# A change to a kernel

A Trainium2 kernel in raw Bass. Each change is traced through the code before it is run; then its result is given, and at the end why.

## The inputs

From the reference program:

~~~python
kernel_name = 'mk_conv_seq_d1_conv_nhwc768_a1ea62'
~~~

The reference program's inputs, by name, type and shape:

~~~text
x: float32 [1, 48, 48, 768]
L0_conv_qkv_w: float32 [768, 2304]
L0_conv_qkv_b: float32 [2304]
L0_conv_proj_w: float32 [768, 768]
L0_conv_proj_b: float32 [768]
L0_conv_rel_pos_h: float32 [95, 64]
L0_conv_rel_pos_w: float32 [95, 64]
L0_conv_ln1_g: float32 [768]
L0_conv_ln1_b: float32 [768]
L0_conv_ln2_g: float32 [768]
L0_conv_ln2_b: float32 [768]
L0_conv_mlp_w1: float32 [768, 3072]
L0_conv_mlp_b1: float32 [3072]
L0_conv_mlp_w2: float32 [3072, 768]
L0_conv_mlp_b2: float32 [768]
~~~

## The kernel

This version passes the check below. Parts that the changes do not touch are left out, as marked.

~~~python
from contextlib import ExitStack
import concourse.bass as bass
from concourse import mybir
P = 128
GRID = 48
TOK = GRID * GRID
C = 768
NH = 12
HD = C // NH
F = 4 * C
KC = C // P
TT = TOK // P
CH = 384
NCH = TOK // CH
REL = 2 * GRID - 1
GW = 2 * REL
# ... lines 17 to 25 left out
ds = bass.ds
def wait(eng, sem, value):
    if isinstance(value, int) and value <= 0:
        return
    eng.wait_ge(sem, value)
def passed(eng, count):
    eng.sem_inc(count, 1)
class Names:
    def __init__(self, nc, ctx):
        self.nc, self.ctx = nc, ctx
    def sb(self, name, shape, dt=F32):
        return self.ctx.enter_context(self.nc.sbuf_tensor(name, shape, dt))
    def ps(self, name, shape):
        return self.ctx.enter_context(self.nc.psum_tensor(name, shape, F32))
    def sem(self, name):
        return self.ctx.enter_context(self.nc.semaphore(name))
# ... lines 42 to 52 left out
def phase_norm1(nc, io, con, scr, pp):
    with ExitStack() as ctx:
# ... lines 55 to 64 left out
        x_in = [n.sem(f"n1_x_in{i}") for i in range(2)]
# ... lines 66 to 69 left out
        raw, w_hi, w_lo = pp["raw"], pp["w_hi"], pp["w_lo"]
        with nc.Block() as block:
            @block.sync
            def _(sp):
# ... lines 74 to 91 left out
            def _(pool):
# ... lines 93 to 97 left out
            def _(v):
# ... lines 99 to 142 left out
            def _(pe):
# ... lines 144 to 157 left out
            def _(act):
# ... lines 159 to 181 left out
def phase_qkv(nc, io, con, scr, pp):
    with ExitStack() as ctx:
# ... lines 184 to 190 left out
        ps = [n.ps(f"qkv_ps{i}", [P, 512]) for i in range(3)]
        gp = [n.ps(f"rel_ps{i}", [P, 512])[:, 0:2 * GW].rearrange("p (a c) -> p a c", a=2) for i in range(3)]
        raw, w_hi, w_lo, xT_hi, xT_lo = (pp[s] for s in ("raw", "w_hi", "w_lo", "xT_hi", "xT_lo"))
        raw_in, w_hi_done, w_lo_done = pp["raw_in"], pp["w_hi_done"], pp["w_lo_done"]
# ... lines 195 to 202 left out
        UNIT = KC * CH
# ... lines 204 to 208 left out
        with nc.Block() as block:
            @block.sync
            def _(sp):
# ... lines 212 to 216 left out
                for u in range(4):
                    def store(ch, u=u):
                        for oc in range(3):
                            sp.wait_ge(lo_done, 18 * u + 3 * ch + oc + 1)
                            row = (3 * (u % 2) + oc) * P
                            dst = scr["qk"][u // 2, :, row:row + P, ds(ch * CH, CH)].rearrange("a p t -> p a t")
                            sp.dma_start(dst, parts[oc][:, :, :].bitcast(F32)).then_inc(out[oc], 16)
# ... lines 224 to 230 left out
                with sp.Fori(0, NH // 2) as i:
                    for p in range(2):
# ... lines 233 to 241 left out
                        rows = bass.AP(g.tensor, base + GRID - 1, [[GRID * GW - 1, GRID], [GW, GRID], [1, GRID]])
# ... lines 243 to 256 left out
            def _(pool):
                pool.wait_ge(q_all_out, 1)
                def load(h, p):
                    wait(pool, g_mm, (TT // 2) * (h - 1))
                    for part in range(2):
                        pool.dma_start(qst[p][part * HD:(part + 1) * HD, :].bitcast(F32),
                                       scr["qk"][0, part, ds(h * HD, HD), :]).then_inc(q_in[p], 16)
# ... lines 264 to 269 left out
            def _(pe):
                for u in range(4):
                    pe.wait_ge(w_lo_done, KC * (u + 1))
                    def product(ch, u=u):
                        for oc in range(3):
                            wait(pe, y_done, 18 * u + 3 * ch + oc - 2)
# ... lines 276 to 294 left out
                pe.wait_ge(w_lo_done, KC * 6)
# ... lines 296 to 305 left out
            def _(act):
                act.sem_inc(g_ev, RING)
                for u in range(4):
                    wait(act, mm, 18 * u)
                    act.wait_ge(raw_in, 16 * (u + 2))
                    def read_out(ch, u=u):
                        act.activation(w_hi[:, ds(((u + 1) % 2) * UNIT + ch * CH, CH)],
                                       raw[:, :, :].rearrange("p k c -> p (k c)")[:, ds(ch * CH, CH)],
                                       ACT.Copy).then_inc(w_hi_done, 1)
                        for oc in range(3):
                            tile = 18 * u + 3 * ch + oc
                            act.wait_ge(mm, tile + 1)
                            wait(act, lo_done, tile - 2)
# ... lines 319 to 328 left out
                act.wait_ge(raw_in, 16 * 6)
                act.activation(w_hi[:, UNIT:2 * UNIT], raw[:, :, :].rearrange("p k c -> p (k c)"),
                               ACT.Copy).then_inc(w_hi_done, KC)
                with act.Fori(0, NH // 2) as i:
                    for p in range(2):
                        for j in range(TT // 2):
# ... lines 335 to 337 left out
                            act.activation(gs[j % 3][:, :, :], gp[j % 3][:, :, :], ACT.Copy).then_inc(g_ev, 1)
                for s in range(3):
                    act.wait_ge(out[s], 16 * 24)
                with act.Fori(0, 2) as half:
                    for t in range(TT):
                        act.wait_ge(v_y, TT * half + t + 1 + RING)
                        act.wait_ge(v_out[t % 3], 16 * (6 * half + t // 3) + 16)
                        act.activation(vparts[t % 3][:, :, 0, :], y[t % 3][:, :].rearrange("p (h d) -> p h d", d=HD),
                                       ACT.Copy).then_inc(v_hi, 1)
            @block.vector
            def _(v):
                v.sem_inc(v_y, RING)
                for u in range(4):
                    def split(ch, u=u):
                        v.wait_ge(w_hi_done, KC * (u + 1) + ch + 1)
                        at = ds(((u + 1) % 2) * UNIT + ch * CH, CH)
                        v.tensor_tensor(w_lo[:, at], raw[:, :, :].rearrange("p k c -> p (k c)")[:, ds(ch * CH, CH)],
                                        w_hi[:, at].bitcast(F32), ALU.subtract).then_inc(w_lo_done, 1)
                        for oc in range(3):
                            tile = 18 * u + 3 * ch + oc
                            v.wait_ge(y_done, tile + 1)
                            wait(v, out[oc], 16 * (6 * u + ch))
                            v.tensor_copy(parts[oc][:, 0, :], y[oc][:, :]).then_inc(hi_done, 1)
                            v.wait_ge(hi_done, tile + 1)
                            v.tensor_tensor(parts[oc][:, 1, :], y[oc][:, :], parts[oc][:, 0, :].bitcast(F32),
                                            ALU.subtract).then_inc(lo_done, 1)
                    rounds(v, u, split)
                v.wait_ge(w_hi_done, KC * 6)
                v.tensor_tensor(w_lo[:, UNIT:2 * UNIT], raw[:, :, :].rearrange("p k c -> p (k c)"),
                                w_hi[:, UNIT:2 * UNIT].bitcast(F32), ALU.subtract).then_inc(w_lo_done, KC)
                with v.Fori(0, 2) as half:
                    for t in range(TT):
                        tile = TT * half + t
                        v.wait_ge(v_mm, tile + 1)
                        v.tensor_tensor(y[t % 3][:, :], ps[t % 3][:, 0:CH], con["v_bias"][:, ds(half * CH, CH)],
                                        ALU.add).then_inc(v_y, 1)
# ... lines 374 to 380 stand in the diff
    with ExitStack() as ctx:
        n_ = Names(nc, ctx)
# ... lines 383 to 392 left out
        sums = [n_.sb(f"sums{i}", [P, 3, 3]) for i in range(2)]
        total = [n_.sb(f"total{i}", [P, 3]) for i in range(2)]
# ... lines 395 to 400 stand in the diff
        q_in = [n_.sem(f"at_q_in{i}") for i in range(2)]
        rel_in = [n_.sem(f"at_rel_in{i}") for i in range(2)]
        k_in, sp_passed = n_.sem("at_k_in"), n_.sem("at_sp_passed")
        v_in = [n_.sem(f"at_v_in{i}") for i in range(3)]
        scored, added, biased = n_.sem("at_scored"), n_.sem("at_added"), n_.sem("at_biased")
        maxed, exped = n_.sem("at_maxed"), n_.sem("at_exped")
        turned, hi_done, lo_done = n_.sem("at_turned"), n_.sem("at_hi_done"), n_.sem("at_lo_done")
        multiplied, oT_done, folded = n_.sem("at_multiplied"), n_.sem("at_oT_done"), n_.sem("at_folded")
# ... lines 409 to 427 left out
        def none(g):
            return isinstance(g, int) and not 0 <= g < GROUPS
        with nc.Block() as block:
            @block.sync
            def _(sp):
                def load_group(g, gi, h):
# ... lines 434 to 436 left out
                    wait(sp, scored, 9 * (g - 1))
                    wait(sp, biased, 9 * (g - 1))
                    passed(sp, sp_passed)
                    for part in range(2):
                        sp.dma_start(qg[p][part * HD:(part + 1) * HD, :].bitcast(F32),
                                     scr["qk"][0, part, ds(h * HD, HD), gi * CH:(gi + 1) * CH]).then_inc(q_in[p], 16)
                    sp.dma_start(relg[p][:, :, :], scr["rel"][ds(g * CH, CH), :].rearrange("(a p) c -> p a c", p=P))\
                        .then_inc(rel_in[p], 16)
                def load_keys(h):
                    wait(sp, scored, 9 * NCH * (h - 1))
                    passed(sp, sp_passed)
                    slot = (h % 2) * 2 * TOK
                    for dup in range(2):
                        for part in range(2):
                            sp.dma_start(keys[dup * HD:(dup + 1) * HD, ds(slot + part * TOK, TOK)].bitcast(F32),
                                         scr["qk"][1, part, ds(h * HD, HD), :]).then_inc(k_in, 16)
                def load_values(h, j):
                    wait(sp, multiplied, TT * (NCH * h - 1) + 6 * (j + 1) if not isinstance(h, int) or h else 0)
                    passed(sp, sp_passed)
                    src = scr["v"][j * 6 * P:(j + 1) * 6 * P, ds(h, 1), :, :].rearrange("(t p) h a d -> p (t h) (a d)", p=P)
                    sp.dma_start(values[:, j * 6:(j + 1) * 6, :].bitcast(F32), src).then_inc(v_in[j], 16)
                def store(g, gi, h):
                    if none(g):
                        return
                    sp.wait_ge(normed, g + 1)
                    passed(sp, sp_passed)
                    dst = scr["o"][gi * CH:(gi + 1) * CH, ds(h * HD, HD)].rearrange("(a p) c -> p a c", p=P)
                    sp.dma_start(dst, o[gi % 2][:, :, :]).then_inc(o_out[gi % 2], 16)
                def head(h, more=True):
                    for gi in range(NCH):
# ... lines 467 to 469 left out
                        store(g - 2, (gi - 2) % NCH, h + (gi - 2) // NCH)
                        later = not (isinstance(h, int) and h == 0)
# ... lines 472 to 476 left out
                        if gi == 1 and more:
                            load_keys(h + 1)
                load_group(0, 0, 0)
                load_keys(0)
# ... lines 481 to 486 stand in the diff
                head(NH - 1, more=False)
                for gi in range(2):
                    store(GROUPS + gi - 2, NCH + gi - 2, NH - 1)
                for s in range(2):
                    sp.wait_ge(o_out[s], 16 * GROUPS // 2)
            @block.gpsimd
            def _(pool):
                def step(g, p, s):
                    if none(g):
                        return
                    n, qt, c = 9 * g + s, s // 3, s % 3
                    if s == 0:
                        pool.wait_ge(rel_in[p], 16 * (g // 2) + 16)
                    wait(pool, added, n - 2)
                    rows = relg[p][:, qt, c * 16:(c + 1) * 16].unsqueeze(2).to_broadcast([P, 16, GRID])
                    cols = relg[p][:, qt, GRID:2 * GRID].unsqueeze(1).to_broadcast([P, 16, GRID])
                    pool.tensor_tensor(bias[c][:, :].rearrange("p (a b) -> p a b", b=GRID), rows, cols,
                                       ALU.add).then_inc(biased, 1)
                groups(pool, step)
            @block.tensor
            def _(pe):
                def step(g, p, s):
# ... lines 509 to 513 left out
                    if not none(g):
                        wait(pe, added, n - 1)
                    if s == 5 and not none(g - 2):
                        pe.wait_ge(normed, g - 1)
                    if s == 3 and not none(g - 2):
                        pe.wait_ge(oT_done, g - 1)
                        if none(g):
                            wait(pe, added, 9 * GROUPS)
# ... lines 522 to 524 left out
                        last.then_inc(folded, 1)
# ... lines 526 to 534 left out
                    if turn:
# ... lines 536 to 538 left out
                        for kt in (2 * u, 2 * u + 1):
                            wait(pe, lo_done, TT * g2 + kt - 2)
# ... lines 541 to 545 left out
                    if product:
# ... lines 547 to 549 left out
                        if u == 0:
                            wait(pe, oT_done, g2)
                        for kt in (2 * u, 2 * u + 1):
# ... lines 553 to 556 left out
                            last.then_inc(multiplied, 1)
                groups(pe, step)
            @block.vector
            def _(v):
                def score_waits(g, p, s):
# ... lines 562 to 564 left out
                    wait(v, turned, TT * (g - 2) + 6 * (c + 1) if not none(g - 2) else 0)
                    v.wait_ge(scored, n + 1)
                    v.wait_ge(biased, n + 1)
                def step(g, p, s):
# ... lines 569 to 572 left out
                    if turn:
                        g2, p2, u = turn
                        for kt in (2 * u, 2 * u + 1):
# ... lines 576 to 578 left out
                            v.tensor_tensor(pT_lo[kt % 6][:, :], turn_ps[kt % 3][:, 0:CH],
                                            pT_hi[kt % 6][:, :].bitcast(F32), ALU.subtract).then_inc(lo_done, 1)
                    else:
                        score_waits(g, p, s)
                    if not none(g):
                        v.tensor_tensor_reduce(
# ... lines 585 to 587 left out
                            accum_out=mx[tile][:, c:c + 1]).then_inc(added, 1)
                        if c == 2:
                            v.wait_ge(added, n + 1)
                            v.tensor_reduce(nmax[tile][:, :], mx[tile][:, :], axis=AX.X, op=ALU.max,
                                            negate=True).then_inc(maxed, 1)
                    if s == 3 and not none(g - 2):
                        v.wait_ge(folded, g - 1)
                        v.wait_ge(inverted, 2 * g - 2)
                        if not none(g - 4):
# ... lines 597 to 601 left out
                    if s == 4 and not none(g - 1):
                        v.wait_ge(exped, 9 * g)
                        v.tensor_reduce(total[1 - p][:, :], sums[1 - p][:, :, :], axis=AX.X,
# ... lines 605 to 614 stand in the diff
                        for kt in (2 * u, 2 * u + 1):
# ... lines 616 to 625 stand in the diff
                        qt, c = s2 // 3, s2 % 3
                        tile = 3 * p2 + qt
                        act.wait_ge(maxed, 3 * g2 + qt + 1)
# ... lines 629 to 641 stand in the diff
        oT_lo = [n.sb(f"pr_oT_lo{i}", [P, KC * P], F32R) for i in range(2)]
        x2 = [n.sb(f"pr_x2{i}", [P, C]) for i in range(2)]
        acc = [n.sb(f"pr_acc{i}", [P, C]) for i in range(2)]
        xn = [n.sb(f"pr_xn{i}", [P, C]) for i in range(2)]
# ... lines 646 to 648 left out
        mv = [n.sb(f"pr_mv{i}", [P, 2]) for i in range(2)]
        rvar = [n.sb(f"pr_rvar{i}", [P, 1]) for i in range(2)]
        rstd = [n.sb(f"pr_rstd{i}", [P, 1]) for i in range(2)]
# ... lines 652 to 666 stand in the diff
            with eng.Fori(2, TT // 2 - 1) as i:
                for p in range(2):
                    step(2 * i + p, p)
            for t in range(TT - 2, TT):
                step(t, t % 2)
# ... lines 672 to 705 stand in the diff
                    pool.wait_ge(x_in[p], 16 * (t // 2) + 16)
                    pool.tensor_tensor(x[p][:, :], x[p][:, :], con["proj_bias"][:, :], ALU.add).then_inc(xb_done, 1)
                def step(t, p):
                    if not (isinstance(t, int) and t + 1 >= TT):
                        add_bias(t + 1, 1 - p)
                    pool.wait_ge(x2_done, t + 1)
# ... lines 712 to 717 stand in the diff
            def _(pe):
                def turn_o(t, p):
                    pe.wait_ge(o_in[p], 16 * (t // 2) + 16)
                    wait(pe, oT_lo_done, t)
                    for k in range(KC):
                        last = pe.transpose(o_ps[:, k // 3, (k % 3) * P:(k % 3 + 1) * P],
                                            o[p][:, k * P:(k + 1) * P], con["ident"][:, :])
                    last.then_inc(oT_done, 1)
                def turn_x(t, p):
                    pe.wait_ge(normed, t + 1)
                    wait(pe, y_done, t)
# ... lines 729 to 732 left out
                def step(t, p):
                    if not (isinstance(t, int) and t + 1 >= TT):
                        turn_o(t + 1, 1 - p)
                    pe.wait_ge(oT_lo_done, t + 1)
                    wait(pe, x2_done, t)
                    for nh in range(2):
                        for k in range(KC):
                            at = slice(k * P, (k + 1) * P)
                            to = slice(k * C + nh * CH, k * C + (nh + 1) * CH)
                            for q, (a, w) in enumerate(((oT_hi, w_hi), (oT_hi, w_lo), (oT_lo, w_hi))):
                                last = pe.matmul(mm_ps[:, nh, 0:CH], a[p][:, at], w[:, to],
                                                 start=(k == 0 and q == 0), stop=(k == KC - 1 and q == 2))
                    last.then_inc(mm, 1)
# ... lines 746 to 752 stand in the diff
            def _(act):
                def high(t, p):
                    act.wait_ge(oT_done, t + 1)
                    wait(act, mm, t - 1)
                    act.activation(oT_hi[p][:, :].rearrange("p (a b) -> p a b", b=CH), o_ps[:, :, 0:CH],
                                   ACT.Copy).then_inc(oT_hi_done, 1)
                def scale_shift(t, p):
                    act.wait_ge(xT_done, t + 1)
                    wait(act, split, 2 * t - 2)
                    for k in range(KC):
                        last = act.activation(y[p][:, k, :], x_ps[:, k // 3, (k % 3) * P:(k % 3 + 1) * P],
                                              ACT.Identity, scale=con["g2"][:, k:k + 1], bias=con["b2n"][:, k:k + 1])
                    last.then_inc(y_done, 1)
                def step(t, p):
                    if not (isinstance(t, int) and t + 1 >= TT):
                        high(t + 1, 1 - p)
                    if not (isinstance(t, int) and t == 0):
# ... lines 770 to 778 stand in the diff
            def _(v):
                def low(t, p):
                    v.wait_ge(oT_hi_done, t + 1)
                    v.tensor_tensor(oT_lo[p][:, :].rearrange("p (a b) -> p a b", b=CH), o_ps[:, :, 0:CH],
                                    oT_hi[p][:, :].bitcast(F32).rearrange("p (a b) -> p a b", b=CH),
                                    ALU.subtract).then_inc(oT_lo_done, 1)
                def split_tile(t, p):
                    v.wait_ge(y_done, t + 1)
                    if not (isinstance(t, int) and t < 2):
                        v.wait_ge(parts_out[p], 16 * (t // 2))
                    v.tensor_copy(parts[p][:, 0, :, :], y[p][:, :, :]).then_inc(split, 1)
                    v.wait_ge(split, 2 * t + 1)
                    v.tensor_tensor(parts[p][:, 1, :, :], y[p][:, :, :], parts[p][:, 0, :, :].bitcast(F32),
                                    ALU.subtract).then_inc(split, 1)
                def step(t, p):
                    if not (isinstance(t, int) and t + 1 >= TT):
                        low(t + 1, 1 - p)
                    v.wait_ge(mm, t + 1)
                    v.wait_ge(xb_done, t + 1)
                    wait(v, acc_done, t - 1)
                    v.tensor_tensor(x2[p][:, :].rearrange("p (a b) -> p a b", b=CH), mm_ps[:, :, 0:CH],
                                    x[p][:, :].rearrange("p (a b) -> p a b", b=CH), ALU.add).then_inc(x2_done, 1)
                    v.wait_ge(x2_done, t + 1)
                    statistics(v, x2[p], stats[p], var_step)
                    v.wait_ge(var_step, 5 * t + 2)
                    if not (isinstance(t, int) and t == 0):
                        split_tile(t - 1, 1 - p)
                    inverse_variance(v, stats[p], mv[p], rvar[p], var_step, t)
                    v.wait_ge(root, t + 1)
# ... lines 808 to 841 stand in the diff
                step(m, m)
            with eng.Fori(1, UNITS // 6 - 1) as i:
                for j in range(6):
                    step(6 * i + j, j)
            for m in range(UNITS - 6, UNITS):
                step(m, m % 6)
# ... lines 848 to 894 stand in the diff
                        for k in range(KC):
# ... lines 896 to 902 stand in the diff
                    tc, slot = j % 3, (j // 3) % 2
                    if tc == 0:
                        pe.wait_ge(split_lo[1], 3 * group_of(m, j) + 3)
                    pe.wait_ge(lo_done, 3 * m + 3)
                    for r in range(6):
                        tt, nh = r // 2, r % 2
                        wait(pe, added, 6 * m + r - 2)
                        for f in range(3):
                            to = slice(f * C + nh * CH, f * C + (nh + 1) * CH)
                            for q, (h, w) in enumerate(((h_hi, w_hi), (h_hi, w_lo), (h_lo, w_hi))):
                                last = pe.matmul(o_ps[r % 3][:, 0:CH], h[j % 2][:, f, tt * P:(tt + 1) * P],
                                                 w[1][slot][:, to], start=(f == 0 and q == 0), stop=(f == 2 and q == 2))
                        last.then_inc(o_mm, 1)
                def step(m, j):
# ... lines 917 to 923 stand in the diff
            def _(act):
                def split_piece(i, fg, slot, piece):
                    at = slice(piece * C, (piece + 1) * C)
                    act.activation(w_hi[i][slot][:, at], raw[i][:, at], ACT.Copy).then_inc(split_hi[i], 1)
                def step(m, j):
                    tc = j % 3
                    fg = group_of(m, j)
                    if tc and not last_group(m):
                        act.wait_ge(raw_in[tc - 1], 16 * (fg + 2))
                        wait(act, o_mm, 18 * fg)
                    if tc == 0:
                        act.wait_ge(b1_done, fg + 1)
                    for f in range(3):
                        if tc and not last_group(m):
                            split_piece(tc - 1, fg + 1, (j // 3 + 1) % 2, f)
                        n = 3 * m + f
                        wait(act, lo_done, n - 2)
# ... lines 941 to 950 stand in the diff
                def split_piece(i, fg, slot, piece):
                    at = slice(piece * C, (piece + 1) * C)
                    v.wait_ge(split_hi[i], 3 * fg + piece + 1)
                    v.tensor_tensor(w_lo[i][slot][:, at], raw[i][:, at], w_hi[i][slot][:, at].bitcast(F32),
# ... lines 955 to 960 stand in the diff
                        v.wait_ge(o_mm, q + 1)
                        wait(v, added, q - 17)
                        at = acc[:, 3 * tc + tt, nh * CH:(nh + 1) * CH]
                        v.tensor_tensor(at, at, o_ps[r % 3][:, 0:CH], ALU.add).then_inc(added, 1)
                def step(m, j):
                    tc = j % 3
                    fg = group_of(m, j)
                    wait(v, o_mm, 6 * (m - 1))
                    for f in range(3):
                        if tc and not last_group(m):
                            split_piece(tc - 1, fg + 1, (j // 3 + 1) % 2, f)
                        n = 3 * m + f
                        v.wait_ge(gelu, n + 1)
                        v.tensor_copy(h_hi[j % 2][:, f, :], y[f][:, :]).then_inc(hi_done, 1)
                        v.wait_ge(hi_done, n + 1)
                        v.tensor_tensor(h_lo[j % 2][:, f, :], y[f][:, :], h_hi[j % 2][:, f, :].bitcast(F32),
# ... lines 977 to 986 stand in the diff
    with ExitStack() as ctx:
        n = Names(nc, ctx)
        def dram(name, shape):
            return nc.dram_tensor(name, shape, F32, kind="Internal").ap()
        scr = {
            "qk": dram("qk_parts", (2, 2, C, TOK)),
            "v": dram("v_parts", (TOK, NH, 2, HD)),
            "g": dram("rel_products", (NH, TOK, GW)),
            "rel": dram("rel_terms", (NH * TOK, 2 * GRID)),
            "o": dram("attention_out", (TOK, C)),
            "acc": dram("x2_plus_b2", (TOK, C)),
            "xT": dram("norm2_parts", (P, 2, KC, TOK)),
        }
        con = {
# ... lines 1001 to 1007 left out
        with ExitStack() as inner:
            m = Names(nc, inner)
            pp = {
                "xT_hi": m.sb("xT_hi", [P, KC, TOK], F32R), "xT_lo": m.sb("xT_lo", [P, KC, TOK], F32R),
                "raw": m.sb("qkv_raw", [P, KC, CH]),
                "w_hi": m.sb("qkv_w_hi", [P, 2 * KC * CH], F32R), "w_lo": m.sb("qkv_w_lo", [P, 2 * KC * CH], F32R),
                "raw_in": m.sem("qkv_raw_in"), "w_hi_done": m.sem("qkv_w_hi_done"), "w_lo_done": m.sem("qkv_w_lo_done"),
# ... lines 1015 to 1024 stand in the diff
    import numpy as np
    import concourse.bacc as bacc
# ... lines 1027 to 1047 left out
    io = {name: nc.dram_tensor(f"in_{name}", a.shape, F32, kind="ExternalInput").ap() for name, a in arrays.items()}
# ... lines 1049 to 1052 left out
~~~

## The check

Each version is built for the chip and then run in the instruction-level simulator with its race detector on. The run must end, and the outputs must be finite and agree with the reference within bounds. A version can fail by a data race, a semaphore race, a deadlock, NaN or inf, wrong values, a read of memory that it has not written, or a refusal by the build. The simulator fills memory that was never written with NaN and refuses most reads of bytes that still belong to an earlier tile. The race detector takes semaphore waits and drains, with what follows from them, as order. Queue order serves between TensorE's matmuls and transposes, except in the row-tile case below; on another engine it does not order a compute instruction's write after an earlier compute instruction's read, whatever the distance. It also counts as data races, when nothing orders them, two engines on one PSUM bank and 32-partition quadrant, reads included; two matmuls from different row tiles of one tiling mode into one bank and quadrant; and two Pool instructions in which different Q7 cores both read or both write the same 16 partitions, the cores being counted from each operand's start partition. A wait on an engine's compute instruction covers its earlier compute instructions. Most reads of SBUF or PSUM bytes last written under another tensor's name are refused, padding included.

## Change 1, to the kernel above

~~~diff
--- before.py
+++ after.py
@@ -374,7 +374,7 @@
                         v.wait_ge(v_hi, tile + 1)
                         v.tensor_tensor(vparts[t % 3][:, :, 1, :], y[t % 3][:, :].rearrange("p (h d) -> p h d", d=HD),
                                         vparts[t % 3][:, :, 0, :].bitcast(F32), ALU.subtract).then_inc(v_lo, 1)
-def phase_attention(nc, con, scr):
+def phase_attention(nc, io, con, scr, nxt):
     KEYS = 2 * CH
     GROUPS = NH * NCH
     LOOP_FROM = 4
@@ -395,6 +395,7 @@
         rinv = [n_.sb(f"rinv{i}", [P, 3]) for i in range(2)]
         oT = [n_.sb(f"oT{i}", [P, CH]) for i in range(2)]
         o = [n_.sb(f"o{i}", [P, 3, HD]) for i in range(2)]
+        w_raw = n_.sb("pr_w_raw", [P, KC * C])
         score_ps = [n_.ps(f"score_ps{i}", [P, 2, 512]) for i in range(2)]
         turn_ps = [n_.ps(f"turn_ps{i}", [P, 512]) for i in range(3)]
         out_ps = n_.ps("out_ps", [P, 512])
@@ -481,6 +482,8 @@
                 load_group(1, 1, 0)
                 for j in range(3):
                     load_values(0, j)
+                sp.dma_start(w_raw[:, :], io["w_proj"].rearrange("p k c -> p (k c)"))\
+                    .then_inc(nxt["w_in"], 16)
                 head(0)
                 with sp.Fori(1, NH - 1) as h:
                     head(h)
@@ -605,10 +608,19 @@
                                         op=ALU.add).then_inc(inverted, 1)
                         v.wait_ge(inverted, 2 * g - 1)
                         v.reciprocal(rinv[1 - p][:, :], total[1 - p][:, :]).then_inc(inverted, 1)
+                    if isinstance(g, int) and g == GROUPS and s >= 3:
+                        at = slice((s - 3) * C, (s - 2) * C)
+                        v.wait_ge(nxt["w_split"], s - 2)
+                        v.tensor_tensor(nxt["w_lo"][:, at], w_raw[:, at],
+                                        nxt["w_hi"][:, at].bitcast(F32), ALU.subtract).then_inc(nxt["w_lo_done"], 1)
                 groups(v, step)
             @block.scalar
             def _(act):
                 def step(g, p, s):
+                    if s == 2 and not none(g - 2):
+                        act.wait_ge(multiplied, TT * (g - 1))
+                        wait(act, folded, g - 3)
+                        act.activation(oT[p][:, :], out_ps[:, 0:CH], ACT.Copy).then_inc(oT_done, 1)
                     turn = earlier(g, p, s, 10)
                     if turn:
                         g2, p2, u = turn
@@ -616,10 +628,6 @@
                             act.wait_ge(turned, TT * g2 + kt + 1)
                             wait(act, multiplied, TT * g2 + kt - 5)
                             act.activation(pT_hi[kt % 6][:, :], turn_ps[kt % 3][:, 0:CH], ACT.Copy).then_inc(hi_done, 1)
-                    if s == 2 and not none(g - 2):
-                        act.wait_ge(multiplied, TT * (g - 1))
-                        wait(act, folded, g - 3)
-                        act.activation(oT[p][:, :], out_ps[:, 0:CH], ACT.Copy).then_inc(oT_done, 1)
                     exp = earlier(g, p, s, 3)
                     if exp:
                         g2, p2, s2 = exp
@@ -629,13 +637,16 @@
                         at = probs[tile][:, c * KEYS:(c + 1) * KEYS]
                         act.activation(at, at, ACT.Exp, bias=nmax[tile][:, 0:1],
                                        accum_out=sums[p2][:, qt, c:c + 1]).then_inc(exped, 1)
+                    if isinstance(g, int) and g == GROUPS and s >= 3:
+                        act.wait_ge(nxt["w_in"], 16)
+                        at = slice((s - 3) * C, (s - 2) * C)
+                        act.activation(nxt["w_hi"][:, at], w_raw[:, at],
+                                       ACT.Copy).then_inc(nxt["w_split"], 1)
                 groups(act, step)
-def phase_proj(nc, io, con, scr):
+def phase_proj(nc, io, con, scr, nxt, mlp):
     with ExitStack() as ctx:
         n = Names(nc, ctx)
-        w_raw = n.sb("pr_w_raw", [P, KC * C])
-        w_hi = n.sb("pr_w_hi", [P, KC * C], F32R)
-        w_lo = n.sb("pr_w_lo", [P, KC * C], F32R)
+        w_hi, w_lo = nxt["w_hi"], nxt["w_lo"]
         o = [n.sb(f"pr_o{i}", [P, C]) for i in range(2)]
         x = [n.sb(f"pr_x{i}", [P, C]) for i in range(2)]
         oT_hi = [n.sb(f"pr_oT_hi{i}", [P, KC * P], F32R) for i in range(2)]
@@ -652,15 +663,14 @@
         o_ps = n.ps("pr_o_ps", [P, 2, 512])
         mm_ps = n.ps("pr_mm_ps", [P, 2, 512])
         x_ps = n.ps("pr_x_ps", [P, 2, 512])
-        w_in, w_split, sp_passed = n.sem("pr_w_in"), n.sem("pr_w_split"), n.sem("pr_sp_passed")
+        sp_passed = n.sem("pr_sp_passed")
         o_in = [n.sem(f"pr_o_in{i}") for i in range(2)]
         x_in = [n.sem(f"pr_x_in{i}") for i in range(2)]
         oT_done, oT_hi_done, oT_lo_done = n.sem("pr_oT_done"), n.sem("pr_oT_hi_done"), n.sem("pr_oT_lo_done")
         xb_done, mm, x2_done, acc_done = n.sem("pr_xb_done"), n.sem("pr_mm"), n.sem("pr_x2_done"), n.sem("pr_acc_done")
         var_step, root, normed = n.sem("pr_var_step"), n.sem("pr_root"), n.sem("pr_normed")
         xT_done, y_done, split = n.sem("pr_xT_done"), n.sem("pr_y_done"), n.sem("pr_split")
-        acc_out = [n.sem(f"pr_acc_out{i}") for i in range(2)]
-        parts_out = [n.sem(f"pr_parts_out{i}") for i in range(2)]
+        acc_out, parts_out = mlp["acc_out"], mlp["parts_out"]
         def tiles(eng, step):
             for t in range(4):
                 step(t, t % 2)
@@ -672,34 +682,43 @@
         with nc.Block() as block:
             @block.sync
             def _(sp):
-                def load(t, p):
+                def load_o(t, p):
                     wait(sp, oT_done, t - 1)
                     passed(sp, sp_passed)
                     sp.dma_start(o[p][:, :], scr["o"][ds(t * P, P), :]).then_inc(o_in[p], 16)
+                def load_x(t, p):
                     wait(sp, x2_done, t - 1)
                     passed(sp, sp_passed)
                     sp.dma_start(x[p][:, :], io["x"][ds(t * P, P), :]).then_inc(x_in[p], 16)
-                def step(t, p):
-                    sp.wait_ge(acc_done, t + 1)
-                    passed(sp, sp_passed)
-                    sp.dma_start(scr["acc"][ds(t * P, P), :], acc[p][:, :]).then_inc(acc_out[p], 16)
-                    if not (isinstance(t, int) and t + 2 >= TT):
-                        load(t + 2, p)
-                    if not (isinstance(t, int) and t == 0):
-                        store(t - 1, 1 - p)
                 def store(t, p):
                     sp.wait_ge(split, 2 * t + 2)
                     passed(sp, sp_passed)
                     sp.dma_start(scr["xT"][:, :, :, ds(t * P, P)], parts[p][:, :, :, :].bitcast(F32))\
                         .then_inc(parts_out[p], 16)
-                load(0, 0)
-                sp.dma_start(w_raw[:, :], io["w_proj"].rearrange("p k c -> p (k c)")).then_inc(w_in, 16)
-                load(1, 1)
+                def step(t, p):
+                    more = not (isinstance(t, int) and t + 2 >= TT)
+                    if more:
+                        load_o(t + 2, p)
+                    if not (isinstance(t, int) and t < 2):
+                        store(t - 2, p)
+                    if more:
+                        load_x(t + 2, p)
+                    if isinstance(t, int) and t == TT - 2:
+                        for s in range(2):
+                            sp.wait_ge(parts_out[s], 32)
+                        for part in range(2):
+                            sp.dma_start(mlp["xT0"][:, part, :, :].bitcast(F32),
+                                         scr["xT"][:, part, :, 0:CH]).then_inc(mlp["x_in0"], 16)
+                for t in range(2):
+                    load_o(t, t)
+                    load_x(t, t)
+                sp.dma_start(mlp["raw"][0][:, :].rearrange("p (k c) -> p k c", c=CH),
+                             io["w_up"][:, :, 0:CH]).then_inc(mlp["raw_in"][0], 16)
+                sp.dma_start(mlp["raw"][1][:, :].rearrange("p (f c) -> p f c", c=C),
+                             io["w_down"][0:CH, :].rearrange("(f p) c -> p f c", p=P)).then_inc(mlp["raw_in"][1], 16)
                 tiles(sp, step)
+                store(TT - 2, 0)
                 store(TT - 1, 1)
-                for s in range(2):
-                    sp.wait_ge(acc_out[s], 16 * TT // 2)
-                    sp.wait_ge(parts_out[s], 16 * TT // 2)
             @block.gpsimd
             def _(pool):
                 def add_bias(t, p):
@@ -712,6 +731,15 @@
                     if not (isinstance(t, int) and t < 2):
                         pool.wait_ge(acc_out[p], 16 * (t // 2))
                     pool.tensor_tensor(acc[p][:, :], x2[p][:, :], con["mlp_bias2"][:, :], ALU.add).then_inc(acc_done, 1)
+                    pool.wait_ge(acc_done, t + 1)
+                    pool.dma_start(scr["acc"][ds(t * P, P), :], acc[p][:, :]).then_inc(acc_out[p], 16)
+                    if isinstance(t, int) and 1 <= t <= 3:
+                        at = slice((t - 1) * C, t * C)
+                        for i in range(2):
+                            pool.wait_ge(mlp["split_hi"][i], t)
+                            pool.tensor_tensor(mlp["w_lo"][i][0][:, at], mlp["raw"][i][:, at],
+                                               mlp["w_hi"][i][0][:, at].bitcast(F32), ALU.subtract)\
+                                .then_inc(mlp["split_lo"][i], 1)
                 add_bias(0, 0)
                 tiles(pool, step)
             @block.tensor
@@ -746,7 +774,7 @@
                     if not (isinstance(t, int) and t == 0):
                         turn_x(t - 1, 1 - p)
                 turn_o(0, 0)
-                pe.wait_ge(w_split, 2)
+                pe.wait_ge(nxt["w_lo_done"], KC)
                 tiles(pe, step)
                 turn_x(TT - 1, 1)
             @block.scalar
@@ -770,9 +798,13 @@
                         scale_shift(t - 1, 1 - p)
                     act.wait_ge(var_step, 5 * t + 5)
                     act.activation(rstd[p][:, :], rvar[p][:, :], ACT.Sqrt).then_inc(root, 1)
+                    if isinstance(t, int) and 1 <= t <= 3:
+                        at = slice((t - 1) * C, t * C)
+                        for i in range(2):
+                            act.wait_ge(mlp["raw_in"][i], 16)
+                            act.activation(mlp["w_hi"][i][0][:, at], mlp["raw"][i][:, at],
+                                           ACT.Copy).then_inc(mlp["split_hi"][i], 1)
                 high(0, 0)
-                act.wait_ge(w_in, 16)
-                act.activation(w_hi[:, :], w_raw[:, :], ACT.Copy).then_inc(w_split, 1)
                 tiles(act, step)
                 scale_shift(TT - 1, 1)
             @block.vector
@@ -808,34 +840,31 @@
                     wait(v, xT_done, t - 1)
                     normalise(v, xn[p], x2[p], mv[p], rstd[p]).then_inc(normed, 1)
                 low(0, 0)
-                v.wait_ge(w_split, 1)
-                v.tensor_tensor(w_lo[:, :], w_raw[:, :], w_hi[:, :].bitcast(F32), ALU.subtract).then_inc(w_split, 1)
                 tiles(v, step)
                 split_tile(TT - 1, 1)
-def phase_mlp(nc, io, con, scr, out, hf):
+def phase_mlp(nc, io, con, scr, out, mlp):
     FG = F // CH
-    UNITS = 3 * FG
+    UNITS = 2 * 3 * FG
     HT = TOK // 2
     with ExitStack() as ctx:
         n_ = Names(nc, ctx)
         def sem(name):
-            return n_.sem(f"ml{hf}_{name}")
-        xT = n_.sb(f"ml{hf}_xT", [P, 2, KC, HT], F32R)
-        acc = n_.sb(f"ml{hf}_acc", [P, HT // P, C])
-        raw = [n_.sb(f"ml{hf}_raw{i}", [P, KC * CH]) for i in range(2)]
-        w_hi = [[n_.sb(f"ml{hf}_w{i}_hi{s}", [P, KC * CH], F32R) for s in range(2)] for i in range(2)]
-        w_lo = [[n_.sb(f"ml{hf}_w{i}_lo{s}", [P, KC * CH], F32R) for s in range(2)] for i in range(2)]
-        y = [n_.sb(f"ml{hf}_y{i}", [P, CH]) for i in range(3)]
-        h_hi = [n_.sb(f"ml{hf}_h_hi{i}", [P, 3, CH], F32R) for i in range(2)]
-        h_lo = [n_.sb(f"ml{hf}_h_lo{i}", [P, 3, CH], F32R) for i in range(2)]
-        h_ps = [n_.ps(f"ml{hf}_h_ps{i}", [P, 512]) for i in range(3)]
-        o_ps = [n_.ps(f"ml{hf}_o_ps{i}", [P, 512]) for i in range(3)]
-        x_in, acc_in, stored = sem("x_in"), sem("acc_in"), sem("stored")
-        raw_in = [sem(f"raw_in{i}") for i in range(2)]
-        split_hi, split_lo = [sem(f"split_hi{i}") for i in range(2)], [sem(f"split_lo{i}") for i in range(2)]
+            return n_.sem(f"ml_{name}")
+        xT = [mlp["xT0"]] + [n_.sb(f"ml_xT{i}", [P, 2, KC, CH], F32R) for i in (1, 2)]
+        acc = n_.sb(f"ml_acc", [P, HT // P, C])
+        raw = mlp["raw"]
+        w_hi, w_lo = mlp["w_hi"], mlp["w_lo"]
+        y = [n_.sb(f"ml_y{i}", [P, CH]) for i in range(3)]
+        h_hi = [n_.sb(f"ml_h_hi{i}", [P, 3, CH], F32R) for i in range(2)]
+        h_lo = [n_.sb(f"ml_h_lo{i}", [P, 3, CH], F32R) for i in range(2)]
+        h_ps = [n_.ps(f"ml_h_ps{i}", [P, 512]) for i in range(3)]
+        o_ps = [n_.ps(f"ml_o_ps{i}", [P, 512]) for i in range(3)]
+        x_in = [mlp["x_in0"], sem("x_in1"), sem("x_in2")]
+        acc_in, stored = [sem(f"acc_in{i}") for i in range(3)], sem("stored")
+        raw_in, split_hi, split_lo = mlp["raw_in"], mlp["split_hi"], mlp["split_lo"]
         h_mm, gelu, hi_done, lo_done = sem("h_mm"), sem("gelu"), sem("h_hi"), sem("h_lo")
         o_mm, added = sem("o_mm"), sem("added")
-        b1 = [n_.sb(f"ml{hf}_b1{i}", [P, 3]) for i in range(2)]
+        b1 = [n_.sb(f"ml_b1_{i}", [P, 3]) for i in range(2)]
         b1_done = sem("b1_done")
         def units(eng, step):
             for m in range(6):
@@ -848,47 +877,73 @@
         def group_of(m, j):
             return (m - j) // 3 + j // 3 if not isinstance(m, int) else m // 3
         def last_group(m):
-            return isinstance(m, int) and m // 3 == FG - 1
+            return isinstance(m, int) and m // 3 == 2 * FG - 1
+        def rows(dram, hf, tc):
+            at = hf * HT + tc * CH
+            return dram[at:at + CH, :].rearrange("(t p) c -> p t c", p=P)
         with nc.Block() as block:
             @block.sync
             def _(sp):
                 def load_raw(i, fg):
                     wait(sp, split_lo[i], 3 * fg)
                     if i == 0:
-                        src = io["w_up"][:, :, ds(fg * CH, CH)]
+                        src = io["w_up"][:, :, ds((fg % FG) * CH, CH)]
                         dst = raw[0][:, :].rearrange("p (k c) -> p k c", c=CH)
                     else:
-                        src = io["w_down"][ds(fg * CH, CH), :].rearrange("(f p) c -> p f c", p=P)
+                        src = io["w_down"][ds((fg % FG) * CH, CH), :].rearrange("(f p) c -> p f c", p=P)
                         dst = raw[1][:, :].rearrange("p (f c) -> p f c", c=C)
                     sp.dma_start(dst, src).then_inc(raw_in[i], 16)
                 def step(m, j):
-                    if j % 3 and not (isinstance(m, int) and m // 3 >= FG - 2):
+                    if j % 3 and not (isinstance(m, int) and m // 3 >= 2 * FG - 2):
                         load_raw(j % 3 - 1, group_of(m, j) + 2)
-                load_raw(0, 0)
-                for part in range(2):
-                    sp.dma_start(xT[:, part, :, :].bitcast(F32), scr["xT"][:, part, :, hf * HT:(hf + 1) * HT]).then_inc(x_in, 16)
-                load_raw(1, 0)
                 load_raw(0, 1)
                 load_raw(1, 1)
-                sp.dma_start(acc[:, :, :], scr["acc"][hf * HT:(hf + 1) * HT, :].rearrange("(t p) c -> p t c", p=P))\
-                    .then_inc(acc_in, 16)
                 units(sp, step)
-                for t in range(HT // P):
-                    sp.wait_ge(added, 6 * (UNITS - 3) + 2 * t + 2)
-                    row = hf * HT + t * P
-                    sp.dma_start(out[row:row + P, :], acc[:, t, :]).then_inc(stored, 16)
-                sp.wait_ge(stored, 16 * (HT // P))
+                for tc in range(3):
+                    sp.wait_ge(added, 6 * (UNITS - 2 + tc))
+                    sp.dma_start(rows(out, 1, tc), acc[:, 3 * tc:3 * tc + 3, :]).then_inc(stored, 16)
+                sp.wait_ge(stored, 16 * 6)
             @block.gpsimd
             def _(pool):
-                for fg in range(FG):
+                def load_tokens(hf, tc):
+                    at = hf * HT + tc * CH
+                    for part in range(2):
+                        pool.dma_start(xT[tc][:, part, :, :].bitcast(F32),
+                                       scr["xT"][:, part, :, at:at + CH]).then_inc(x_in[tc], 16)
+                def load_acc(hf, tc):
+                    pool.dma_start(acc[:, 3 * tc:3 * tc + 3, :], rows(scr["acc"], hf, tc)).then_inc(acc_in[tc], 16)
+                def copy_bias(fg):
                     wait(pool, gelu, 9 * (fg - 1))
-                    pool.tensor_copy(b1[fg % 2][:, :], con["mlp_b1"][:, 3 * fg:3 * fg + 3]).then_inc(b1_done, 1)
+                    at = 3 * (fg % FG)
+                    pool.tensor_copy(b1[fg % 2][:, :], con["mlp_b1"][:, at:at + 3]).then_inc(b1_done, 1)
+                copy_bias(0)
+                load_tokens(0, 1)
+                load_acc(0, 0)
+                load_tokens(0, 2)
+                load_acc(0, 1)
+                load_acc(0, 2)
+                for s in range(2):
+                    pool.wait_ge(mlp["parts_out"][s], 16 * TT // 2)
+                    pool.wait_ge(mlp["acc_out"][s], 16 * TT // 2)
+                for fg in range(1, FG + 1):
+                    copy_bias(fg)
+                for tc in range(3):
+                    m = 3 * (FG - 1) + tc
+                    pool.wait_ge(h_mm, 3 * m + 3)
+                    load_tokens(1, tc)
+                    pool.wait_ge(added, 6 * m + 6)
+                    pool.dma_start(rows(out, 0, tc), acc[:, 3 * tc:3 * tc + 3, :]).then_inc(stored, 16)
+                    pool.wait_ge(stored, 16 * (tc + 1))
+                    load_acc(1, tc)
+                for fg in range(FG + 1, 2 * FG):
+                    copy_bias(fg)
             @block.tensor
             def _(pe):
                 def hidden(m, j):
                     tc, slot = j % 3, (j // 3) % 2
                     if tc == 0:
                         pe.wait_ge(split_lo[0], 3 * group_of(m, j) + 3)
+                    pe.wait_ge(x_in[tc], 32 * (m // (3 * FG)) + 32)
                     for f in range(3):
                         n = 3 * m + f
                         wait(pe, gelu, n - 2)
@@ -896,7 +951,7 @@
                             w0 = k * CH + f * P
                             for q, (w, part) in enumerate(((w_hi, 0), (w_hi, 1), (w_lo, 0))):
                                 last = pe.matmul(h_ps[f][:, 0:CH], w[0][slot][:, w0:w0 + P],
-                                                 xT[:, part, k, tc * CH:(tc + 1) * CH],
+                                                 xT[tc][:, part, k, :],
                                                  start=(k == 0 and q == 0), stop=(k == KC - 1 and q == 2))
                         last.then_inc(h_mm, 1)
                 def down(m, j):
@@ -917,7 +972,6 @@
                     hidden(m, j)
                     if not (isinstance(m, int) and m == 0):
                         down(m - 1, (j - 1) % 6)
-                pe.wait_ge(x_in, 32)
                 units(pe, step)
                 down(UNITS - 1, 5)
             @block.scalar
@@ -941,10 +995,6 @@
                         act.wait_ge(h_mm, n + 1)
                         act.activation(y[f][:, :], h_ps[f][:, 0:CH], ACT.Gelu,
                                        bias=b1[(j // 3) % 2][:, f:f + 1]).then_inc(gelu, 1)
-                for i in range(2):
-                    act.wait_ge(raw_in[i], 16)
-                    for piece in range(3):
-                        split_piece(i, 0, 0, piece)
                 units(act, step)
             @block.vector
             def _(v):
@@ -955,6 +1005,7 @@
                                     ALU.subtract).then_inc(split_lo[i], 1)
                 def add_up(m, j):
                     tc = j % 3
+                    v.wait_ge(acc_in[tc], 16 * (m // (3 * FG)) + 16)
                     for r in range(6):
                         tt, nh = r // 2, r % 2
                         q = 6 * m + r
@@ -977,10 +1028,6 @@
                                         ALU.subtract).then_inc(lo_done, 1)
                     if not (isinstance(m, int) and m == 0):
                         add_up(m - 1, (j - 1) % 6)
-                for i in range(2):
-                    for piece in range(3):
-                        split_piece(i, 0, 0, piece)
-                v.wait_ge(acc_in, 16)
                 units(v, step)
                 add_up(UNITS - 1, 5)
 def build(nc, io, out):
@@ -1015,10 +1062,28 @@
             }
             phase_norm1(nc, io, con, scr, pp)
             phase_qkv(nc, io, con, scr, pp)
-        phase_attention(nc, con, scr)
-        phase_proj(nc, io, con, scr)
-        for hf in range(2):
-            phase_mlp(nc, io, con, scr, out, hf)
+        with ExitStack() as rest:
+            r = Names(nc, rest)
+            mlp = {
+                "x_in0": r.sem("ml_x_in0"),
+                "acc_out": [r.sem(f"pr_acc_out{i}") for i in range(2)],
+                "parts_out": [r.sem(f"pr_parts_out{i}") for i in range(2)],
+                "raw_in": [r.sem(f"ml_raw_in{i}") for i in range(2)],
+                "split_hi": [r.sem(f"ml_split_hi{i}") for i in range(2)],
+                "split_lo": [r.sem(f"ml_split_lo{i}") for i in range(2)],
+            }
+            proj = {
+                "w_hi": r.sb("pr_w_hi", [P, KC * C], F32R), "w_lo": r.sb("pr_w_lo", [P, KC * C], F32R),
+                "w_in": r.sem("pr_w_in"), "w_split": r.sem("pr_w_split"), "w_lo_done": r.sem("pr_w_lo_done"),
+            }
+            phase_attention(nc, io, con, scr, proj)
+            mlp["raw"] = [r.sb(f"ml_raw{i}", [P, KC * CH]) for i in range(2)]
+            second = [slice(i * KC * CH, (i + 1) * KC * CH) for i in range(2)]
+            mlp["w_hi"] = [[r.sb(f"ml_w{i}_hi", [P, KC * CH], F32R), proj["w_hi"][:, second[i]]] for i in range(2)]
+            mlp["w_lo"] = [[r.sb(f"ml_w{i}_lo", [P, KC * CH], F32R), proj["w_lo"][:, second[i]]] for i in range(2)]
+            mlp["xT0"] = r.sb("ml_xT0", [P, 2, KC, CH], F32R)
+            phase_proj(nc, io, con, scr, proj, mlp)
+            phase_mlp(nc, io, con, scr, out, mlp)
 def kernel(x, L0_conv_qkv_w, L0_conv_qkv_b, L0_conv_proj_w, L0_conv_proj_b, L0_conv_rel_pos_h, L0_conv_rel_pos_w,
            L0_conv_ln1_g, L0_conv_ln1_b, L0_conv_ln2_g, L0_conv_ln2_b, L0_conv_mlp_w1, L0_conv_mlp_b1,
            L0_conv_mlp_w2, L0_conv_mlp_b2):
~~~

### Trace

1. Hunks in diff order.
 - Attention takes `io` and `nxt`. It adds `w_raw` (18432 bytes per partition) and one sync DMA on `nxt["w_in"]`.
 - Attention Vector and Scalar split `w_proj` in six chunks at `g == GROUPS, s >= 3`. The Scalar `oT` copy moves ahead of the turn copy.
 - proj uses `nxt["w_hi"]`, `nxt["w_lo"]` and the shared semaphores `acc_out`, `parts_out`. The sync loads and stores are reordered, the final waits on both semaphores go, and the Pool queue stores `acc`.
 - proj preloads the MLP `raw`, splits it on Scalar and Pool at t = 1..3, and loads `xT0` at t = 16.
 - The MLP becomes one phase of 48 units: `xT` in three buffers, `acc_in` per third, and token, accumulator and first-half output DMAs on Pool.
 - build allocates the shared buffers. Slot 1 of the MLP weights is a slice of the proj weights.

2. Weight split in attention. Scalar does s = 3..8, chunks 0..5, after `w_in` 16. Vector waits `w_split >= s - 2`, so 1..6, and `w_lo_done` reaches 6. PE waits `nxt["w_lo_done"], KC` = 6. Each chunk is written before it is read. Closed.

3. Can the moved `oT` copy deadlock? At s = 2 Scalar waits `multiplied` TT*(g-1), all of group g-2. The turn delay is 10, so unit 8 of group g-2 was copied at s = 0. The turn at s = 2 is group g-1, u = 1. PE's turn of kt 2 and 3 waits `lo_done` of at most 18(g-1)+1, which is kt = 0, made at s = 1. PE's score wait is `added >= n - 1`, also met by earlier Vector steps. The product's delay is left out, but the s = 3 wait on `oT_done` fits a last product by s = 2. Nothing printed needs this step's turn copy first. No cycle is found.

4. proj on sync. At step t, `load_o(t+2)` needs `oT_done` t+1, `store(t-2)` needs `split` 2t-2, and `load_x(t+2)` needs `x2_done` t+1. Vector at step t runs `split_tile(t-1)`, which waits for the store of t-3, issued at sync step t-1. That step's `load_o(t+1)` needs `oT_done` t, already produced. Closed. `store(16)` and `store(17)` come after the loop.

5. Early `xT0`: columns 0..383 are tiles 0, 1, 2. Waits of 32 on both `parts_out` cover tiles 0, 2 and 1, 3. Each parity has one store in flight, since `split_tile` waits for the earlier one, so the count is unambiguous. Closed.

6. MLP preload. Scalar splits `raw` at t = 1..3 after `raw_in` 16; Pool waits `split_hi >= t` and raises `split_lo` to 3. `load_raw(i, 1)` waits `split_lo` 3. Operands are SBUF tensors, which Pool may use. Slot 1 of `w_hi` keeps the tensor name `pr_w_hi`, and its last readers are proj matmuls of the earlier block. Closed.

7. MLP middle trips. FG = 8, UNITS = 48. Sync loads groups 2..15 and stops at m//3 >= 14. At m = 21, Pool waits `h_mm` 66, reloads `xT[0]`, waits `added` 132, stores and waits `stored` 16, then reloads `acc`. PE at m = 24 waits `x_in` 64. Vector at m = 24 waits `acc_in` 32. For tc = 2, `added` 144 needs Vector step 24, whose bias group 8 was copied before this loop. Group 9 is needed only at m = 27. No cycle. Sync's stores wait for `added` 276 and so cannot satisfy Pool's `stored` waits early.

8. Are the DRAM tiles read at MLP start complete? Vector's split of 16 and 17 waited `parts_out` 128, so tiles 0..15 landed. Pool's acc steps 16 and 17 waited `acc_out` 128, likewise. The first-half loads need only tiles 0..8. Closed for DRAM.

9. What of the SBUF sources of the last stores? In proj, tiles 16 and 17 of `acc` are stored by Pool, and tiles 16 and 17 of `parts` by sync, each with only its completion semaphore. The removed lines were `sp.wait_ge(acc_out[s], 16 * TT // 2)` and the same for `parts_out`. The 144 wait now sits in MLP Pool, after `load_tokens(0, 1)`, `load_acc(0, 0)`, `load_tokens(0, 2)`, `load_acc(0, 1)` and `load_acc(0, 2)`. Meanwhile the proj `ExitStack` has released those buffers.

10. Do new buffers land there? Both phases allocate from the same base, after `xT0`, taking the context-managed allocations as a stack.
 - proj: `o` 0–6144, `x` to 12288, `oT_hi` to 18432, `oT_lo` to 24576, `x2` to 30720, `acc` 30720–36864, `xn` to 43008. Lines 646-648 then hold `y`, `parts` and `stats`. `y` (2 × 3072) and `parts` (2 × 6144) end near 61440 in either order.
 - MLP: `xT[1]` 0–18432, `xT[2]` 18432–36864, `acc` 36864–64512.
 So `load_tokens(0, 2)` writes over both proj `acc` buffers, and the three `load_acc` DMAs write over both proj `parts` buffers. Both happen before the 144 waits.

11. Does anything else order them? The `parts` stores come from sync and the overwriting loads from Pool. The Trainium skill's DMA page says that nothing orders DMAs across the engines and that the author's ordering is the completion semaphore. Engines meeting at a block's end does not show that a DMA from sync has completed. Vector's last waits reach 128, one store short on each parity. How Block ends is not printed; an implied DMA completion there would be the only cover. The passing code waited explicitly for both semaphores at that spot, so it does not rely on such cover.

12. Space. The MLP total from `xT` (55296), `acc` (27648), `raw` (18432), weights (73728), `y` (4608) and `h` (18432) is 198144 both before and after. Attention gains 36864 + 18432 = 55296. Keys 36864, probs 55296, values 9216, bias 9216, `pT` 18432 and small buffers come to about 139000, giving about 194300 plus constants. That lies under the limit of about 208 KiB if the unseen constants stay small.

13. Weighing: the weight handover, counts and half switch hold. The fault met first is the release of proj `parts` and `acc` with stores of tiles 16 and 17 pending. The MLP's opening Pool DMAs write the same bytes ahead of the waits that would order them. The forecast is a data race between a store's SBUF read and a load's SBUF write; the residual doubt is what a block's end guarantees and the exact allocation.

Verdict before the run: it fails with a data race (chance of passing: 18 in 100).

### Result

The version failed with a data race.

~~~text
RaceCondition: Single-core race (core 0)
WRITE(ml_acc) without proper synchronization with prior op READ(pr_parts0) that updates pr_parts_out0 to 144, but this WRITE only waited on pr_parts_out0 >= 128. Both are SDMA packets (numbered per (queue, engine) ring, over the whole run, in the order their producers registered them): prior is packets on HWDGE queue of SP (qSPDynamicHW) engines 0,1,2,3,4,5,6,7,8,9,10,11,12,13,14,15 (#706 on engine 0); current is packets on SWDGE queue 0 (qPoolDynamic) engines 0,1,2,3,4,5,6,7,8,9,10,11,12,13,14,15 (#47 on engine 0): different DMA queues, and nothing but a waited semaphore orders packets across [cut]
Prior Instruction I-6359 :  SP DMACopy out=[dt.float32@norm2_parts_set+2048:[[2304, 1536], [1, 1], [1, 128]]] in=[dt.float32@pr_parts0_set:[[1536, 128], [128, 12], [1, 128]]] queue=qSPDynamicHW mode=Copy oob_is_err=True cce_op=AluOpType.bypass single_packet=False ant_dge_precooked=False  update:S[pr_parts_out0]+=16
Current Instruction I-7400 :  PL DMACopy out=[dt.float32@ml_acc_set+2304:[[6912, 128], [768, 3], [1, 768]]] in=[dt.float32@x2_plus_b2_set+294912:[[768, 128], [98304, 3], [1, 768]]] queue=qPoolDynamic mode=Copy oob_is_err=True cce_op=AluOpType.bypass single_packet=False ant_dge_precooked=False  update:S[ml_acc_in1]+=16
~~~

## Trying a fix

Steps 9 to 11 found it: `ml_acc` is written by I-7400 (`ml_acc_in1`, so `load_acc(0, 1)`) over `pr_parts0`, still read by I-6359, with `pr_parts_out0` waited only to 128. The waits for 144, on both semaphore pairs, must precede Pool's first loads.

~~~diff
--- before.py
+++ after.py
@@ -917,4 +917,7 @@
                     at = 3 * (fg % FG)
                     pool.tensor_copy(b1[fg % 2][:, :], con["mlp_b1"][:, at:at + 3]).then_inc(b1_done, 1)
+                for s in range(2):
+                    pool.wait_ge(mlp["parts_out"][s], 16 * TT // 2)
+                    pool.wait_ge(mlp["acc_out"][s], 16 * TT // 2)
                 copy_bias(0)
                 load_tokens(0, 1)
@@ -923,7 +926,4 @@
                 load_acc(0, 1)
                 load_acc(0, 2)
-                for s in range(2):
-                    pool.wait_ge(mlp["parts_out"][s], 16 * TT // 2)
-                    pool.wait_ge(mlp["acc_out"][s], 16 * TT // 2)
                 for fg in range(1, FG + 1):
                     copy_bias(fg)
~~~

Each semaphore reaches 144 through nine stores already issued in proj, so the waits end without help from the MLP. They now precede every Pool load, and also `copy_bias(0)`, whose `b1_done` gates Scalar's first `y` and so Vector's first `h_hi`. No count or allocation changes. The remaining risk is a second fault in the middle trips or the half switch, which the simulator had not yet reached; recounting `x_in`, `acc_in`, `stored` and `b1_done` there finds none. Chance of passing: 86 in 100.

The patched version stopped with an error in the simulator.

~~~text
RuntimeError: Attempt to update semaphore #139 ml_x_in0 in software dma but it must start at 0 and instead its value is 32
~~~

### A second try, on top of the first

The first race is gone; another fault, hidden by it, now shows. The simulator refuses `ml_x_in0` in a software DMA: its value is 32, but must be 0. The two `xT0` loads come from sync in proj and bring it to 32; Pool's first DMA on it is `load_tokens(1, 0)`, in the half switch. The Trainium skill's DMA page asks for a dedicated semaphore that is 0 at its first DMA use. A repair must keep `ml_x_in0` on one kind of queue. Moving the `xT0` loads to Pool, with both `parts_out` waits, keeps PE's counts 32 and 64; a second semaphore would complicate PE's looped wait. `stored` mixes the queues too, Pool first and then sync; sync gets its own, counted to 48.

~~~diff
--- before.py
+++ after.py
@@ -704,10 +704,4 @@
                     if more:
                         load_x(t + 2, p)
-                    if isinstance(t, int) and t == TT - 2:
-                        for s in range(2):
-                            sp.wait_ge(parts_out[s], 32)
-                        for part in range(2):
-                            sp.dma_start(mlp["xT0"][:, part, :, :].bitcast(F32),
-                                         scr["xT"][:, part, :, 0:CH]).then_inc(mlp["x_in0"], 16)
                 for t in range(2):
                     load_o(t, t)
@@ -734,4 +728,10 @@
                     pool.wait_ge(acc_done, t + 1)
                     pool.dma_start(scr["acc"][ds(t * P, P), :], acc[p][:, :]).then_inc(acc_out[p], 16)
+                    if isinstance(t, int) and t == TT - 2:
+                        for s in range(2):
+                            pool.wait_ge(parts_out[s], 32)
+                        for part in range(2):
+                            pool.dma_start(mlp["xT0"][:, part, :, :].bitcast(F32),
+                                           scr["xT"][:, part, :, 0:CH]).then_inc(mlp["x_in0"], 16)
                     if isinstance(t, int) and 1 <= t <= 3:
                         at = slice((t - 1) * C, t * C)
@@ -862,4 +862,5 @@
         x_in = [mlp["x_in0"], sem("x_in1"), sem("x_in2")]
         acc_in, stored = [sem(f"acc_in{i}") for i in range(3)], sem("stored")
+        last_stored = sem("last_stored")
         raw_in, split_hi, split_lo = mlp["raw_in"], mlp["split_hi"], mlp["split_lo"]
         h_mm, gelu, hi_done, lo_done = sem("h_mm"), sem("gelu"), sem("h_hi"), sem("h_lo")
@@ -902,6 +903,6 @@
                 for tc in range(3):
                     sp.wait_ge(added, 6 * (UNITS - 2 + tc))
-                    sp.dma_start(rows(out, 1, tc), acc[:, 3 * tc:3 * tc + 3, :]).then_inc(stored, 16)
-                sp.wait_ge(stored, 16 * 6)
+                    sp.dma_start(rows(out, 1, tc), acc[:, 3 * tc:3 * tc + 3, :]).then_inc(last_stored, 16)
+                sp.wait_ge(last_stored, 16 * 3)
             @block.gpsimd
             def _(pool):
~~~

`ml_x_in0` is now raised only by Pool DMAs and starts at 0; PE still sees 32, then 64. At t = 16 the waits of 32 cover tiles 0 to 3, and those stores depend on no later Pool step. Pool already waits `stored` 48, and sync waits its own 48. One more semaphore is needed. The chief risk is a fault later in the second half, which no run has reached; the counts there hold when recounted. Chance of passing: 86 in 100.

The patched version passed the check.

The run confirms both patches together: the race and the refusal are gone, though the patched version was not run on a chip. In the first try, "must precede Pool's first loads" is too wide: by step 10's layout `parts` lies under `load_acc` alone, so `load_tokens(0, 1)` need not wait for that race. Moving the wait on `acc_out` ahead of the first loads and the separate `last_stored` were not tested alone and are not proven necessary. In the second try, "must keep `ml_x_in0` on one kind of queue" goes beyond the message, which asks only that the value be 0 where software DMAs begin to raise it.

## Why change 1 failed

Two rules decide the case. For bytes shared by DMAs on different queues, the Trainium skill's DMA page gives the completion semaphore as the ordering an author has. Before the change, `sp.wait_ge(parts_out[s], 16 * TT // 2)` at the end of proj protected the freed `parts` buffers.

The second fault was hidden by the first. The same page asks that a DMA semaphore be dedicated and 0 at its first DMA use, and the simulator applies this to the first software DMA on it. Before the change `x_in` was raised only by the MLP's sync DMAs, with a semaphore of its own for each half. The change let sync raise one semaphore in proj and Pool raise it again at the half switch; the waits on its counts were right, but its starting value was not.

A chip would be at risk from the race: a load landing early would put accumulator data into the normalised tile stored to `scr["xT"]`. No chip run is shown.

The trace in hindsight. The forecast of the trace was right about the race, and steps 9 to 11 decided it. It missed the second fault.

Step 13 is false in "counts and half switch hold": the counts do, but the half switch was refused. Steps 5 and 7 gave `x_in[0]` to sync and then to Pool without asking what its value was at Pool's first DMA.

Step 13 is likely false too in "release of proj `parts` and `acc`" as far as `acc` goes. Those stores run on Pool's own queue, as does `load_tokens(0, 2)`, which came before the reported load and was not reported. Within one ring a later packet's write comes after an earlier packet's read. That order holds only where both packets are on one engine's ring; the patched version waits for `acc_out` anyway.

Steps 3 and 12 rested on left-out lines. Whether `stored`, raised by Pool first and by sync later, would have been accepted stays open, since the patched version separates the two.

To carry over. When final waits on sync's DMA stores move out of a phase that frees its SBUF buffers, list the next phase's first writes to those bytes and check that each comes after a wait for the full store count, here 144 and not 128, or after one from which the stores' completion follows, unless it is a DMA write whose packets follow the store's reads in the same rings. When a DMA moves to another engine's queue, check also that its semaphore is still 0 at the first software DMA that raises it.
